# Building the dispatch-spreading constants (`dT` clear and `both` selector) on GpSimd at kernel start instead of on VectorE mid-kernel

A Trainium2 kernel in raw Bass, reviewed for correctness before it was run.

## The reference

~~~python
import numpy as np
import jax
import jax.numpy as jnp
def _softmax(x, axis=-1):
    return jax.nn.softmax(x, axis=axis)
def _gelu(x):
    return jax.nn.gelu(x, approximate=True)
def _silu(x):
    return jax.nn.silu(x)
def _sigmoid(x):
    return jax.nn.sigmoid(x)
def _layernorm(x, axis=-1, eps=1e-05):
    m = jnp.mean(x, axis=axis, keepdims=True)
    v = jnp.var(x, axis=axis, keepdims=True)
    return (x - m) / jnp.sqrt(v + eps)
def _scatter_add(tgt, idx, src, axis=0):
    return tgt.at[idx].add(src)
def _segment_sum(src, seg, n):
    return jax.ops.segment_sum(src, seg, n)
kernel_name = 'mk_vit_tower_d1_tok_img256_r4_5933b8'
def setup_inputs(seed: int=0):
    np.random.seed(seed)
    _w = jnp.asarray
    def _rec_inputs():
        import jax
        import jax.numpy as jnp
        _rk = jax.random.key(seed)
        x = -0.0003702 + 0.999946 * jax.random.normal(jax.random.fold_in(_rk, 1), (64, 1, 96, 96), jnp.float32)
        return x
    x = _rec_inputs()
    def _L0_tok_setup():
        import jax, jax.numpy as jnp
        import numpy as np
        PH, PW = (64, 25)
        SH, SW = (64, 12)
        def _unfold(x, ph, pw, sh, sw):
            B, C, H, W = x.shape
            nh = (H - ph) // sh + 1
            nw = (W - pw) // sw + 1
            rows = jnp.arange(nh)[:, None] * sh + jnp.arange(ph)[None, :]
            cols = jnp.arange(nw)[:, None] * sw + jnp.arange(pw)[None, :]
            p = x[:, :, rows, :]
            p = p[:, :, :, :, cols]
            p = jnp.transpose(p, (0, 2, 4, 1, 3, 5))
            return p.reshape(B, nh * nw, C * ph * pw)
        key = jax.random.key(seed)
        kx, kw = jax.random.split(key, 2)
        x = jax.random.normal(kx, (64, 1, 64, 1000), dtype=jnp.float32)
        in_dim = 1 * PH * PW
        weight = jax.random.normal(kw, (in_dim, 64), dtype=jnp.float32) / np.sqrt(in_dim).astype(np.float32)
        bias = jnp.zeros((64,), dtype=jnp.float32)
        return {'x': x, 'weight': weight, 'bias': bias}
    _L0_tok_all = _L0_tok_setup()
    _L0_tok_in = {k: v for k, v in _L0_tok_all.items() if k in ('weight', 'bias')}
    del _L0_tok_all
    def _L0_attn_setup():
        import jax, jax.numpy as jnp
        import numpy as np
        SEQ_LEN = 512
        EMBED_DIM = 64
        BATCH = 8
        LN_EPS = 1e-05
        def _layernorm(x, g, b):
            mu = jnp.mean(x, axis=-1, keepdims=True)
            var = jnp.mean(jnp.square(x - mu), axis=-1, keepdims=True)
            return (x - mu) * jax.lax.rsqrt(var + LN_EPS) * g + b
        key = jax.random.key(seed)
        ks = jax.random.split(key, 8)
        C = EMBED_DIM
        x = jax.random.normal(ks[0], (BATCH, SEQ_LEN, C), dtype=jnp.float32)
        qkv_w = jax.random.normal(ks[1], (C, 3 * C), dtype=jnp.float32) * 0.02
        qkv_b = jnp.zeros((3 * C,), dtype=jnp.float32)
        proj_w = jax.random.normal(ks[2], (C, C), dtype=jnp.float32) * 0.02
        proj_b = jnp.zeros((C,), dtype=jnp.float32)
        ln1_g = jnp.ones((C,), dtype=jnp.float32)
        ln1_b = jnp.zeros((C,), dtype=jnp.float32)
        ln2_g = jnp.ones((C,), dtype=jnp.float32)
        ln2_b = jnp.zeros((C,), dtype=jnp.float32)
        bias_table = jax.random.truncated_normal(ks[3], -2.0, 2.0, (2 * SEQ_LEN - 1,), dtype=jnp.float32) * 0.02
        scale = jnp.asarray(1.0 / np.sqrt(C), dtype=jnp.float32)
        return {'x': x, 'ln1_g': ln1_g, 'ln1_b': ln1_b, 'qkv_w': qkv_w, 'qkv_b': qkv_b, 'bias_table': bias_table, 'scale': scale, 'proj_w': proj_w, 'proj_b': proj_b, 'ln2_g': ln2_g, 'ln2_b': ln2_b}
    _L0_attn_all = _L0_attn_setup()
    _L0_attn_in = {k: v for k, v in _L0_attn_all.items() if k in ('ln1_g', 'ln1_b', 'qkv_w', 'qkv_b', 'bias_table', 'scale', 'proj_w', 'proj_b', 'ln2_g', 'ln2_b')}
    del _L0_attn_all
    def _L0_ffn_setup():
        import jax, jax.numpy as jnp
        import numpy as np
        D_MODEL = 64
        N_EXPERTS = 16
        HIDDEN = 128
        SCALE = 0.02
        key = jax.random.key(seed)
        ks = jax.random.split(key, 5)
        x = jax.random.normal(ks[0], (4, 2048, D_MODEL), dtype=jnp.float32)
        gate_w = jax.random.normal(ks[1], (D_MODEL, N_EXPERTS), dtype=jnp.float32) * SCALE
        gate_b = jnp.zeros((N_EXPERTS,), dtype=jnp.float32)
        w1 = jax.random.normal(ks[2], (N_EXPERTS, D_MODEL, HIDDEN), dtype=jnp.float32) * SCALE
        w2 = jax.random.normal(ks[3], (N_EXPERTS, D_MODEL, HIDDEN), dtype=jnp.float32) * SCALE
        w3 = jax.random.normal(ks[4], (N_EXPERTS, HIDDEN, D_MODEL), dtype=jnp.float32) * SCALE
        return {'x': x, 'gate_w': gate_w, 'gate_b': gate_b, 'w1': w1, 'w2': w2, 'w3': w3}
    _L0_ffn_all = _L0_ffn_setup()
    _L0_ffn_in = {k: v for k, v in _L0_ffn_all.items() if k in ('gate_w', 'gate_b', 'w1', 'w2', 'w3')}
    del _L0_ffn_all
    return {'x': x, 'L0_tok_weight': _L0_tok_in['weight'], 'L0_tok_bias': _L0_tok_in['bias'], 'L0_attn_ln1_g': _L0_attn_in['ln1_g'], 'L0_attn_ln1_b': _L0_attn_in['ln1_b'], 'L0_attn_qkv_w': _L0_attn_in['qkv_w'], 'L0_attn_qkv_b': _L0_attn_in['qkv_b'], 'L0_attn_bias_table': _L0_attn_in['bias_table'], 'L0_attn_scale': _L0_attn_in['scale'], 'L0_attn_proj_w': _L0_attn_in['proj_w'], 'L0_attn_proj_b': _L0_attn_in['proj_b'], 'L0_attn_ln2_g': _L0_attn_in['ln2_g'], 'L0_attn_ln2_b': _L0_attn_in['ln2_b'], 'L0_ffn_gate_w': _L0_ffn_in['gate_w'], 'L0_ffn_gate_b': _L0_ffn_in['gate_b'], 'L0_ffn_w1': _L0_ffn_in['w1'], 'L0_ffn_w2': _L0_ffn_in['w2'], 'L0_ffn_w3': _L0_ffn_in['w3']}
def reference(x, L0_tok_weight, L0_tok_bias, L0_attn_ln1_g, L0_attn_ln1_b, L0_attn_qkv_w, L0_attn_qkv_b, L0_attn_bias_table, L0_attn_scale, L0_attn_proj_w, L0_attn_proj_b, L0_attn_ln2_g, L0_attn_ln2_b, L0_ffn_gate_w, L0_ffn_gate_b, L0_ffn_w1, L0_ffn_w2, L0_ffn_w3):
    import jax
    import jax.numpy as jnp
    def _L0_tok_ref(x, weight, bias):
        import jax, jax.numpy as jnp
        import numpy as np
        PH, PW = (64, 25)
        SH, SW = (64, 12)
        def _unfold(x, ph, pw, sh, sw):
            B, C, H, W = x.shape
            nh = (H - ph) // sh + 1
            nw = (W - pw) // sw + 1
            rows = jnp.arange(nh)[:, None] * sh + jnp.arange(ph)[None, :]
            cols = jnp.arange(nw)[:, None] * sw + jnp.arange(pw)[None, :]
            p = x[:, :, rows, :]
            p = p[:, :, :, :, cols]
            p = jnp.transpose(p, (0, 2, 4, 1, 3, 5))
            return p.reshape(B, nh * nw, C * ph * pw)
        p = _unfold(x, PH, PW, SH, SW)
        return jax.nn.gelu(jnp.einsum('bnk,kd->bnd', p, weight) + bias, approximate=False)
    def _L0_attn_ref(x, ln1_g, ln1_b, qkv_w, qkv_b, bias_table, scale, proj_w, proj_b, ln2_g, ln2_b):
        import jax, jax.numpy as jnp
        import numpy as np
        SEQ_LEN = 512
        EMBED_DIM = 64
        BATCH = 8
        LN_EPS = 1e-05
        def _layernorm(x, g, b):
            mu = jnp.mean(x, axis=-1, keepdims=True)
            var = jnp.mean(jnp.square(x - mu), axis=-1, keepdims=True)
            return (x - mu) * jax.lax.rsqrt(var + LN_EPS) * g + b
        B, N, C = x.shape
        h = _layernorm(x, ln1_g, ln1_b)
        qkv = h @ qkv_w + qkv_b
        q, k, v = jnp.split(qkv, 3, axis=-1)
        coords = jnp.arange(N)
        rel_idx = coords[None, :] - coords[:, None] + (N - 1)
        rel_bias = bias_table[rel_idx]
        attn = jnp.einsum('bnc,bmc->bnm', q, k) + rel_bias
        attn = jax.nn.softmax(attn, axis=-1) * scale
        out = jnp.einsum('bnm,bmc->bnc', attn, v)
        out = out @ proj_w + proj_b
        out = _layernorm(out, ln2_g, ln2_b)
        return out
    def _L0_ffn_ref(x, gate_w, gate_b, w1, w2, w3):
        import jax, jax.numpy as jnp
        import numpy as np
        D_MODEL = 64
        N_EXPERTS = 16
        HIDDEN = 128
        SCALE = 0.02
        n_experts = w1.shape[0]
        logits = jnp.einsum('bsd,de->bse', x, gate_w) + gate_b
        probs = jax.nn.softmax(logits, axis=-1)
        top_probs, top_idx = jax.lax.top_k(probs, 2)
        top_probs = top_probs / jnp.sum(top_probs, axis=-1, keepdims=True)
        dispatch = jnp.sum(jax.nn.one_hot(top_idx, n_experts, dtype=x.dtype) * top_probs[..., None], axis=-2)
        h1 = jnp.einsum('bsd,edh->bseh', x, w1)
        h2 = jnp.einsum('bsd,edh->bseh', x, w2)
        hidden = jax.nn.silu(h1) * h2
        expert_out = jnp.einsum('bseh,eho->bseo', hidden, w3)
        return jnp.einsum('bseo,bse->bso', expert_out, dispatch)
    h = _L0_tok_ref(x, L0_tok_weight, L0_tok_bias)
    h = h + _L0_attn_ref(_layernorm(h, axis=-1), L0_attn_ln1_g, L0_attn_ln1_b, L0_attn_qkv_w, L0_attn_qkv_b, L0_attn_bias_table, L0_attn_scale, L0_attn_proj_w, L0_attn_proj_b, L0_attn_ln2_g, L0_attn_ln2_b)
    h = h + _L0_ffn_ref(_layernorm(h, axis=-1), L0_ffn_gate_w, L0_ffn_gate_b, L0_ffn_w1, L0_ffn_w2, L0_ffn_w3)
    return h
_drawn_inputs = setup_inputs
def setup_inputs(seed=0):
    import zlib
    import numpy as np
    out = dict(_drawn_inputs(seed))
    spreads = {'L0_tok_bias': (0.0, 0.1),
     'L0_attn_ln1_g': (1.0, 0.6),
     'L0_attn_ln1_b': (0.0, 0.8),
     'L0_attn_qkv_b': (0.0, 0.455),
     'L0_attn_proj_b': (0.0, 0.1),
     'L0_attn_ln2_g': (1.0, 0.2),
     'L0_attn_ln2_b': (0.0, 0.1),
     'L0_ffn_gate_b': (0.0, 0.8)}
    factors = {'L0_attn_qkv_w': 4.601,
     'L0_attn_bias_table': 8.0,
     'L0_attn_proj_w': 2.842,
     'L0_ffn_gate_w': 8.0,
     'L0_ffn_w1': 8.0,
     'L0_ffn_w2': 8.0,
     'L0_ffn_w3': 8.0}
    for name, (base, spread) in spreads.items():
        noise = np.random.default_rng([zlib.crc32(name.encode()), seed]).standard_normal(out[name].shape)
        drawn = base * np.exp(spread * noise) if base else spread * noise
        out[name] = jnp.asarray(drawn.astype(out[name].dtype))
    for name, factor in factors.items():
        out[name] = (out[name] * factor).astype(out[name].dtype)
    return out
~~~

## The kernel before

This version passed the check below.

~~~python
from contextlib import ExitStack
import concourse.bass as bass
from concourse import mybir
ALU = mybir.AluOpType
ACT = mybir.ActivationFunctionType
F32 = mybir.dt.float32
F32R = mybir.dt.float32r
U32 = mybir.dt.uint32
AX_X = mybir.AxisListType.X
IMAGES, SIDE = 64, 96
PH, PW, STRIDE = 64, 25, 12
SEQ = (SIDE - PW) // STRIDE + 1
C = 64
COLS = STRIDE * (SEQ - 1) + PW
HCOLS = (COLS + 1) // 2
HSTEP = STRIDE // 2
TAPS = (PW + 1) // 2
TILE_IMAGES = 16
TOK = TILE_IMAGES * SEQ
TILES = IMAGES // TILE_IMAGES
CHUNK = 2
CHUNKS = TILES // CHUNK
CTOK = CHUNK * TOK
ALL = TILES * TOK
MASKED = -1.0e30
EXPERTS, HIDDEN, TOP = 16, 128, 2
GROUP = EXPERTS
EPS = 1e-5
FFN_COLS = 2 * GROUP * HIDDEN + GROUP * C
WARM = 8
BLOCKS = SEQ + 1
TCOLS = TILE_IMAGES * BLOCKS
H0_COL = 256
F = (2, 3, 5, 2)
KEEP, KEEP1 = 12, 2
PAIRS = EXPERTS // 2
LOW_ROW = 32
UPS = ([(0, p) for p in range(6)] + [(1, 0), (0, 6), (1, 1), (0, 7)] + [(1, p) for p in range(2, PAIRS)])
SMALL, SMALL_COLS = {}, 0
for _name, _rows, _n in (("tokb", 128, 1), ("ln1_b", C, 1), ("ln1_g", C, 1), ("scale", TOK, 1), ("qkv", C + 1, 3 * C),
                         ("proj", C + 1, C), ("ln2_g", C + 1, C), ("ln2_b", TOK, C), ("rel", TOK, SEQ),
                         ("gate_w", 128, EXPERTS), ("gate_b", 1, EXPERTS)):
    SMALL[_name] = (_rows, SMALL_COLS, _n)
    SMALL_COLS += _n
def vit_tower(nc, img_in, tokw_in, small_in, ffn_in, out):
    with ExitStack() as ctx:
        def sb(name, shape, dt=F32):
            return ctx.enter_context(nc.sbuf_tensor(name, shape, dt))
        def bank(name):
            return ctx.enter_context(nc.psum_tensor(name, [128, 512], F32))
        def two_banks(name):
            return ctx.enter_context(nc.psum_tensor(name, [128, 2, 512], F32))
        def sem(name):
            return ctx.enter_context(nc.semaphore(name))
        ps_up = [two_banks("ps_c"), two_banks("ps_a")]
        ps_c, ps_a = [[pair[:, c, :] for c in range(CHUNKS)] for pair in ps_up]
        ps_b = [bank(f"ps_b{c}") for c in range(CHUNKS)]
        ps_p = bank("ps_p")
        ps_d = bank("ps_d")
        ps_y = ps_d
        ps_o = [ps_p, ps_d]
        img = sb("img", [128, IMAGES, HCOLS])
        tokw = sb("tokw", [128, TAPS, C])
        small = sb("small", [128, SMALL_COLS])
        warm = sb("warm", [128, 512], mybir.dt.bfloat16)
        ident = sb("ident", [128, 128])
        fold2 = sb("fold2", [128, C])
        half_neg = sb("half_neg", [128, TILES])
        lnL = sb("lnL", [C + 1, C + 1])
        wT = sb("wT", [C, 3, C + 1])
        G = sb("G", [C + 1, C + 1])
        projm = sb("projm", [C + 1, 1])
        projX = sb("projX", [C + 1, 2 * C])
        VW = sb("VW", [C + 1, 2 * C])
        relmask = sb("relmask", [TOK, TOK])
        ones_row = sb("ones_row", [1, TOK])
        iota16 = sb("iota16", [TOK, EXPERTS])
        tokw2 = sb("tokw2", [128, HSTEP, 2, C])
        pre = sb("pre", [128, CHUNKS, CTOK])
        h0 = sb("h0", [TOK, TILES, C])
        h0b = sb("h0b", [TOK, TILES, C])
        y = sb("y", [TOK, TILES, C])
        yT = sb("yT", [C + 1, ALL])
        Z = sb("Z", [C + 1, ALL])
        V = sb("V", [TOK + 1, TILES, 2 * C])
        P = sb("P", [TOK, TILES, TOK + 1])
        PT = sb("PT", [TOK + 1, TILES, TOK])
        h1 = sb("h1", [TOK, TILES, C])
        x3 = sb("x3", [TOK, TILES, 2, C])
        xT = sb("xT", [128, ALL])
        stats = sb("stats", [TOK, 3, TILES, 6])
        mv = sb("mv", [TOK, 3, TILES, 2])
        ve = sb("ve", [TOK, 3, TILES])
        rstd = sb("rstd", [TOK, 3, TILES])
        nmax = sb("nmax", [TOK, TILES])
        eps_sum2 = sb("eps_sum2", [TOK, TILES])
        top8 = sb("top8", [TOK, TILES, 8])
        idx8 = sb("idx8", [TOK, TILES, 8], U32)
        gap = sb("gap", [TOK, TILES])
        tnh = sb("tnh", [TOK, TILES])
        wtop = sb("wtop", [TOK, TILES, TOP])
        hot = sb("hot", [TOK, TILES, TOP, EXPERTS])
        disp = sb("disp", [TOK, TILES, EXPERTS])
        dT = sb("dT", [LOW_ROW + EXPERTS, ALL], F32R)
        both = sb("both", [LOW_ROW + EXPERTS, PAIRS, 2, C], F32R)
        xd = sb("xd", [128, PAIRS, ALL])
        w12 = sb("w12", [128, 2, EXPERTS, HIDDEN])
        w3 = sb("w3", [128, EXPERTS * C])
        sil = sb("sil", [HIDDEN, PAIRS, 2, ALL])
        hid = sb("hid", [HIDDEN, PAIRS, 2, ALL])
        ysum = sb("ysum", [128, ALL])
        res = sb("res", [TOK, TILES, C])
        def part(name):
            rows, c0, n = SMALL[name]
            return small[0:rows, c0:c0 + n]
        tokb, lnb, g1col, qkvR, projR, g2row, b2row, scale_c, rel_rows, gate_w, gate_row = (
            part(n) for n in ("tokb", "ln1_b", "ln1_g", "qkv", "proj", "ln2_g", "ln2_b", "scale", "rel",
                              "gate_w", "gate_b"))
        def pair_of_taps(r0, r1):
            return tokw[:, 0:2 * HSTEP, :].rearrange("p (h r) d -> p r h d", h=2)[:, r0:r1, :, :]
        def blocks_of(c):
            return ps_a[c][:, 0:CHUNK * TCOLS].rearrange("p (b n) -> p b n", n=BLOCKS)
        def in_tokens(rows):
            return rows.rearrange("p (b n) -> p b n", n=SEQ)
        def up_weights(i, h, p):
            return w12[h * C:(h + 1) * C, i, h * PAIRS + p, :]
        def w3_of(e):
            return w3[:, e * C:(e + 1) * C]
        s_tokw, s_small, s_out = sem("s_tokw"), sem("s_small"), sem("s_out")
        s_img = [sem(f"s_img{t}") for t in range(TILES)]
        s_w, s_w3 = [sem("s_w1"), sem("s_w2")], sem("s_w3")
        warm_ready = sem("warm_ready")
        pool_const = sem("pool_const")
        ident_ready = sem("ident_ready")
        mask_ready = sem("mask_ready")
        half_ready = sem("half_ready")
        ones_ready = sem("ones_ready")
        fold_ready = sem("fold_ready")
        lnL_ready = sem("lnL_ready")
        projX_ready = sem("projX_ready")
        wT_psum, wT_ready = sem("wT_psum"), sem("wT_ready")
        GV_psum, GV_ready = sem("GV_psum"), sem("GV_ready")
        tokw2_ready, conv_done = sem("tokw2_ready"), sem("conv_done")
        upper_ready, lower_ready = sem("upper_ready"), sem("lower_ready")
        h0_psum, h0_done = sem("h0_psum"), sem("h0_done")
        ve_ready, rstd_ready = sem("ve_ready"), sem("rstd_ready")
        h0b_ready = sem("h0b_ready")
        y_ready, yT_psum, yT_ready = sem("y_ready"), sem("yT_psum"), sem("yT_ready")
        Z_psum, Z_ready, V_psum, V_ready = sem("Z_psum"), sem("Z_ready"), sem("V_psum"), sem("V_ready")
        score_done, max_ready, exp_done = sem("score_done"), sem("max_ready"), sem("exp_done")
        PT_psum, PT_ready = sem("PT_psum"), sem("PT_ready")
        attn_done, h1_ready, x3_ready = sem("attn_done"), sem("h1_ready"), sem("x3_ready")
        xT_psum, xT_ready = sem("xT_psum"), sem("xT_ready")
        logit_done, gap_ready, tanh_done = sem("logit_done"), sem("gap_ready"), sem("tanh_done")
        disp_ready, dT_psum, dT_high, dT_ready = sem("disp_ready"), sem("dT_psum"), sem("dT_high"), sem("dT_ready")
        both_ready, D_psum, xd_ready = sem("both_ready"), sem("D_psum"), sem("xd_ready")
        gates_up, silu_done = sem("gates_up"), sem("silu_done")
        values_up, hid_ready = sem("values_up"), sem("hid_ready")
        down_done, ysum_ready = sem("down_done"), sem("ysum_ready")
        res_psum, res_ready = sem("res_psum"), sem("res_ready")
        dve_step = sem("dve_step")
        pool_step = sem("pool_step")
        out_dst = out.rearrange("(t i) n d -> (i n) t d", t=TILES)
        block = ctx.enter_context(nc.Block())
        @block.sync
        def _(sp):
            def tile_in(t):
                b = slice(t * TILE_IMAGES, (t + 1) * TILE_IMAGES)
                sp.dma_start(img[:, b, :], img_in[t]).then_inc(s_img[t], 16)
            sp.dma_start(tokw[:], tokw_in).then_inc(s_tokw, 16)
            for t in range(CHUNK):
                tile_in(t)
            sp.dma_start(small[:], small_in).then_inc(s_small, 16)
            for t in range(CHUNK, TILES):
                tile_in(t)
            sp.wait_ge(s_img[TILES - 1], 16)
            for i in range(2):
                c0 = i * EXPERTS * HIDDEN
                sp.dma_start(w12[:, i, :, :], ffn_in[0, :, c0:c0 + EXPERTS * HIDDEN].rearrange(
                    "k (e h) -> k e h", e=EXPERTS)).then_inc(s_w[i], 16)
            sp.dma_start(w3[:], ffn_in[0, :, 2 * EXPERTS * HIDDEN:FFN_COLS]).then_inc(s_w3, 16)
            sp.wait_ge(res_ready, CHUNKS)
            sp.dma_start(out_dst, res[:]).then_inc(s_out, 16)
            sp.wait_ge(s_out, 16)
        @block.gpsimd
        def _(pool):
            n_step = [0]
            def link(ins):
                n_step[0] += 1
                ins.then_inc(pool_step, 1)
                pool.wait_ge(pool_step, n_step[0])
            nc.gpsimd.memset(half_neg[:], -0.5).then_inc(half_ready, 1)
            link(nc.gpsimd.memset(ident[:], 0.0))
            nc.gpsimd.affine_select(out=ident[:], in_=ident[:], compare_op=ALU.not_equal, fill=1.0, base=0,
                                    pattern=[[-1, 128]], channel_multiplier=1).then_inc(ident_ready, 1)
            nc.gpsimd.memset(ones_row[:], 1.0).then_inc(ones_ready, 1)
            pool.wait_ge(s_small, 16)
            rel_b = rel_rows.rearrange("p (a j) -> p a j", a=1).to_broadcast([TOK, TILE_IMAGES, SEQ])
            mask3 = relmask[:].rearrange("p (b j) -> p b j", j=SEQ)
            link(nc.gpsimd.affine_select(out=mask3, in_=rel_b, compare_op=ALU.is_ge, fill=MASKED, base=0,
                                         pattern=[[-SEQ, TILE_IMAGES], [0, SEQ]], channel_multiplier=1))
            nc.gpsimd.affine_select(out=mask3, in_=mask3, compare_op=ALU.is_ge, fill=MASKED, base=SEQ - 1,
                                    pattern=[[SEQ, TILE_IMAGES], [0, SEQ]], channel_multiplier=-1
                                    ).then_inc(mask_ready, 1)
            nc.gpsimd.iota(iota16[:], pattern=[[1, EXPERTS]], base=0, channel_multiplier=0,
                           allow_small_or_imprecise_dtypes=True).then_inc(pool_const, 1)
            def power(k, c, n):
                pool.wait_ge(ve_ready, n)
                t = slice(c * CHUNK, (c + 1) * CHUNK)
                nc.gpsimd.tensor_tensor(rstd[:, k, t], ve[:, k, t], half_neg[0:TOK, t],
                                        ALU.pow).then_inc(rstd_ready, 1)
            for n, (k, c) in enumerate(LN_ORDER):
                power(k, c, n + 1)
        @block.scalar
        def _(act):
            nc.scalar.preload_act_table(ACT.Gelu)
            act.wait_ge(s_tokw, 16)
            nc.scalar.copy(tokw2[:, HSTEP // 2:HSTEP, :, :], pair_of_taps(HSTEP // 2, HSTEP)).then_inc(tokw2_ready, 1)
            act.wait_ge(s_small, 16)
            for c in range(CHUNKS):
                act.wait_ge(conv_done, c + 1)
                nc.scalar.activation(in_tokens(pre[0:C, c, :]), blocks_of(c)[0:C, :, 0:SEQ], ACT.Identity,
                                     bias=tokb[0:C, :]).then_inc(upper_ready, 1)
                if c:
                    nc.scalar.copy(in_tokens(pre[C:128, c, :]), blocks_of(c)[C:128, :, 1:BLOCKS]
                                   ).then_inc(lower_ready, 1)
                act.wait_ge(h0_psum, c + 1)
                nc.scalar.activation(h0[:, c * CHUNK:(c + 1) * CHUNK, :],
                                     ps_a[c][0:TOK, H0_COL:H0_COL + CHUNK * C].rearrange("p (t d) -> p t d", t=CHUNK),
                                     ACT.Gelu).then_inc(h0_done, 1)
            nc.scalar.preload_act_table(ACT.Exp)
            for c in range(CHUNKS):
                t0 = c * CHUNK
                act.wait_ge(max_ready, c + 1)
                for t in range(CHUNK):
                    nc.scalar.activation(P[:, t0 + t, 0:TOK], ps_c[c][0:TOK, t * TOK:(t + 1) * TOK], ACT.Exp,
                                         bias=nmax[:, t0 + t:t0 + t + 1],
                                         accum_out=P[:, t0 + t, TOK:TOK + 1]).then_inc(exp_done, 1)
                act.wait_ge(V_psum, c + 1)
                nc.scalar.copy(V[0:TOK, t0:t0 + CHUNK, :], ps_b[c][0:TOK, 0:CHUNK * 2 * C].rearrange(
                    "p (t n) -> p t n", t=CHUNK)).then_inc(V_ready, 1)
            nc.scalar.preload_act_table(ACT.Silu)
            for c in range(CHUNKS):
                act.wait_ge(xT_psum, c + 1)
                nc.scalar.copy(xT[:, c * CTOK:(c + 1) * CTOK], ps_b[c][:, 0:CTOK]).then_inc(xT_ready, 1)
            for p in range(PAIRS):
                act.wait_ge(gates_up, p + 1)
                nc.scalar.activation(sil[:, p, :, :], ps_up[slot_of(0, p)][:, :, 0:ALL], ACT.Silu
                                     ).then_inc(silu_done, 1)
                if p == 1:
                    act.wait_ge(gap_ready, 1)
                    nc.scalar.activation(tnh[:], gap[:], ACT.Tanh, scale=0.5).then_inc(tanh_done, 1)
                if p == 3:
                    act.wait_ge(dT_psum, 1)
                    act.wait_ge(both_ready, 3)
                    nc.scalar.copy(dT[0:EXPERTS, :], ps_p[0:EXPERTS, 0:ALL]).then_inc(dT_high, 1)
            act.wait_ge(down_done, 1)
            for c in range(CHUNKS):
                cols = slice(c * CTOK, (c + 1) * CTOK)
                nc.scalar.copy(ysum[:, cols], ps_y[:, cols]).then_inc(ysum_ready, 1)
        @block.vector
        def _(dve):
            n_step = [0]
            def step(*instructions):
                for ins in instructions:
                    n_step[0] += 1
                    ins.then_inc(dve_step, 1)
            def caught_up():
                dve.wait_ge(dve_step, n_step[0])
            def link(*instructions):
                step(*instructions)
                caught_up()
            nc.vector.memset(warm[:], 0.0).then_inc(warm_ready, 1)
            nc.vector.memset(lnL[C:C + 1, 0:C], 0.0).then_inc(lnL_ready, 1)
            nc.vector.memset(lnL[C:C + 1, C:C + 1], 1.0).then_inc(lnL_ready, 1)
            nc.vector.memset(yT[C:C + 1, :], 1.0).then_inc(lnL_ready, 1)
            dve.wait_ge(ident_ready, 1)
            nc.vector.tensor_tensor(fold2[:], ident[:, 0:C], ident[:, C:128], ALU.add).then_inc(fold_ready, 1)
            dve.wait_ge(s_tokw, 16)
            nc.vector.tensor_copy(tokw2[:, 0:HSTEP // 2, :, :], pair_of_taps(0, HSTEP // 2)).then_inc(tokw2_ready, 1)
            dve.wait_ge(s_small, 16)
            nc.vector.tensor_copy(lnL[0:C, C:C + 1], lnb).then_inc(lnL_ready, 1)
            nc.vector.tensor_scalar(lnL[0:C, 0:C], ident[0:C, 0:C], g1col, None, ALU.mult
                                    ).then_inc(lnL_ready, 1)
            link(nc.vector.tensor_reduce(projm[:], projR, AX_X, ALU.add))
            link(nc.vector.tensor_scalar(projm[:], projm[:], 1.0 / C, None, ALU.mult))
            link(nc.vector.tensor_scalar(projX[:, 0:C], projR, projm[:, 0:1], None, ALU.subtract))
            nc.vector.tensor_tensor(projX[:, C:2 * C], projX[:, 0:C], g2row, ALU.mult).then_inc(projX_ready, 1)
            dve.wait_ge(projX_ready, 1)
            nc.vector.tensor_copy(V[TOK:TOK + 1, :, :], projX[C:C + 1, :].rearrange("p (a n) -> p a n", a=1)
                                  .to_broadcast([1, TILES, 2 * C])).then_inc(GV_ready, 1)
            dve.wait_ge(conv_done, 1)
            nc.vector.tensor_copy(in_tokens(pre[C:128, 0, :]), blocks_of(0)[C:128, :, 1:BLOCKS]).then_inc(lower_ready, 1)
            dve.wait_ge(wT_psum, 1)
            nc.vector.tensor_copy(wT[:], ps_p[0:C, 0:3 * (C + 1)].rearrange("p (i n) -> p i n", i=3)
                                  ).then_inc(wT_ready, 1)
            def bn(sources, k, c):
                t0 = c * CHUNK
                link(*[nc.vector.bn_stats(stats[:, k, t0 + t, :], sources[t]) for t in range(CHUNK)])
                link(*[nc.vector.bn_aggr(mv[:, k, t0 + t, :], stats[:, k, t0 + t, :]) for t in range(CHUNK)])
            def normal_stats(k, c, sources, mul, add):
                t0 = c * CHUNK
                bn(sources, k, c)
                nc.vector.tensor_scalar(ve[:, k, t0:t0 + CHUNK], mv[:, k, t0:t0 + CHUNK, 1], mul, add,
                                        ALU.mult, ALU.add).then_inc(ve_ready, 1)
            def h0_of(c):
                return [h0[:, c * CHUNK + t, :] for t in range(CHUNK)]
            def spread_consts():
                nc.vector.memset(dT[:].bitcast(F32), 0.0).then_inc(both_ready, 1)
                link(nc.vector.memset(both[:].bitcast(F32), 0.0))
                for r in (0, LOW_ROW):
                    one_hot = ident[r:r + EXPERTS, r:r + EXPERTS].rearrange("k (h p a) -> k p h a", h=2, a=1)
                    nc.vector.tensor_copy(both[r:r + EXPERTS, :, :, :], one_hot.to_broadcast([EXPERTS, PAIRS, 2, C])
                                          ).then_inc(both_ready, 1)
            def copy_maps():
                dve.wait_ge(GV_psum, 1)
                nc.vector.tensor_copy(G[:], ps_d[0:C + 1, 0:C + 1]).then_inc(GV_ready, 1)
                nc.vector.tensor_scalar(VW[:], ps_d[0:C + 1, 128:128 + 2 * C], scale_c[0:C + 1, :], None, ALU.mult
                                        ).then_inc(GV_ready, 1)
            def stats_in(c):
                dve.wait_ge(h0_done, c + 1)
                normal_stats(0, c, h0_of(c), 1.0 + EPS, EPS * EPS)
                for t in range(CHUNK):
                    nc.vector.tensor_tensor(h0b[:, c * CHUNK + t, :], h0_of(c)[t], b2row, ALU.add).then_inc(h0b_ready, 1)
            def norm_in(c):
                dve.wait_ge(rstd_ready, LN_ORDER.index((0, c)) + 1)
                for t in range(CHUNK):
                    g = c * CHUNK + t
                    nc.vector.tensor_scalar(y[:, g, :], h0_of(c)[t], mv[:, 0, g, 0:1], rstd[:, 0, g:g + 1],
                                            ALU.subtract, ALU.mult).then_inc(y_ready, 1)
            def copy_yT(c):
                dve.wait_ge(yT_psum, c + 1)
                nc.vector.tensor_copy(yT[0:C, c * CTOK:(c + 1) * CTOK], ps_a[c][0:C, 256:256 + CTOK]
                                      ).then_inc(yT_ready, 1)
            def copy_Z(c):
                dve.wait_ge(Z_psum, c + 1)
                nc.vector.tensor_copy(Z[:, c * CTOK:(c + 1) * CTOK], ps_a[c][0:C + 1, 0:CTOK]).then_inc(Z_ready, 1)
            def row_max(c):
                t0 = c * CHUNK
                dve.wait_ge(score_done, c + 1)
                nc.vector.tensor_reduce(nmax[:, t0:t0 + CHUNK],
                                        ps_c[c][0:TOK, 0:CTOK].rearrange("p (t m) -> p t m", t=CHUNK),
                                        AX_X, ALU.max, negate=True).then_inc(max_ready, 1)
            def square_sums(c):
                t = slice(c * CHUNK, (c + 1) * CHUNK)
                dve.wait_ge(exp_done, CHUNK * (c + 1))
                step(nc.vector.scalar_tensor_tensor(eps_sum2[:, t], P[:, t, TOK], EPS, P[:, t, TOK],
                                                    ALU.mult, ALU.mult))
            def copy_PT(c):
                t0 = c * CHUNK
                dve.wait_ge(PT_psum, c + 1)
                nc.vector.tensor_copy(PT[:, t0:t0 + CHUNK, :], ps_a[c][0:TOK + 1, 0:CTOK].rearrange(
                    "p (t m) -> p t m", t=CHUNK)).then_inc(PT_ready, 1)
            def attn_of(c):
                return [ps_o[c][0:TOK, t * 2 * C:t * 2 * C + 2 * C] for t in range(CHUNK)]
            def stats_out(c):
                dve.wait_ge(attn_done, c + 1)
                t0 = c * CHUNK
                bn([v[:, 0:C] for v in attn_of(c)], 1, c)
                nc.vector.tensor_tensor(ve[:, 1, t0:t0 + CHUNK], mv[:, 1, t0:t0 + CHUNK, 1],
                                        eps_sum2[:, t0:t0 + CHUNK], ALU.add).then_inc(ve_ready, 1)
            def residual(c):
                t0 = c * CHUNK
                dve.wait_ge(h0b_ready, CHUNK * (c + 1))
                dve.wait_ge(rstd_ready, LN_ORDER.index((1, c)) + 1)
                step(*[nc.vector.scalar_tensor_tensor(h1[:, t0 + t, :], attn_of(c)[t][:, C:2 * C],
                                                      rstd[:, 1, t0 + t:t0 + t + 1], h0b[:, t0 + t, :],
                                                      ALU.mult, ALU.add) for t in range(CHUNK)])
            def stats_x(c):
                t0 = c * CHUNK
                caught_up()
                normal_stats(2, c, [h1[:, t0 + t, :] for t in range(CHUNK)], 1.0, EPS)
            def norm_x(c):
                dve.wait_ge(rstd_ready, LN_ORDER.index((2, c)) + 1)
                for t in range(CHUNK):
                    g = c * CHUNK + t
                    nc.vector.tensor_scalar(x3[:, g, :, :], h1[:, g:g + 1, :].to_broadcast([TOK, 2, C]),
                                            mv[:, 2, g, 0:1], rstd[:, 2, g:g + 1], ALU.subtract, ALU.mult
                                            ).then_inc(x3_ready, 1)
            stats_in(0)
            copy_maps()
            norm_in(0)
            copy_yT(0)
            stats_in(1)
            copy_Z(0)
            norm_in(1)
            row_max(0)
            copy_yT(1)
            square_sums(0)
            copy_Z(1)
            copy_PT(0)
            row_max(1)
            stats_out(0)
            square_sums(1)
            copy_PT(1)
            residual(0)
            stats_out(1)
            stats_x(0)
            residual(1)
            stats_x(1)
            norm_x(0)
            norm_x(1)
            spread_consts()
            def weigh(p):
                dve.wait_ge(D_psum, p + 1)
                nc.vector.tensor_tensor(xd[:, p, :], ps_b[p % 2][:, 0:ALL], xT[:], ALU.mult).then_inc(xd_ready, 1)
            def hidden(p):
                dve.wait_ge(values_up, p + 1)
                dve.wait_ge(silu_done, p + 1)
                nc.vector.tensor_tensor(hid[:, p, :, :], ps_up[slot_of(1, p)][:, :, 0:ALL], sil[:, p, :, :], ALU.mult
                                        ).then_inc(hid_ready, 1)
            dve.wait_ge(logit_done, 1)
            lg = ps_p[0:TOK, 0:TILES * EXPERTS].rearrange("p (t e) -> p t e", t=TILES)
            link(*[nc.vector.max(top8[:, t, :], lg[:, t, :]) for t in range(TILES)])
            nc.vector.tensor_tensor(gap[:], top8[:, :, 0], top8[:, :, 1], ALU.subtract).then_inc(gap_ready, 1)
            link(*[nc.vector.max_index(idx8[:, t, :], top8[:, t, :], lg[:, t, :]) for t in range(TILES)])
            dve.wait_ge(pool_const, 1)
            step(*[nc.vector.tensor_tensor(
                hot[:, :, k, :],
                iota16[:].rearrange("p (a e) -> p a e", a=1).to_broadcast([TOK, TILES, EXPERTS]),
                idx8[:, :, k:k + 1].to_broadcast([TOK, TILES, EXPERTS]), ALU.is_equal) for k in range(TOP)])
            dve.wait_ge(tanh_done, 1)
            link(nc.vector.tensor_scalar(wtop[:, :, 0], tnh[:], 0.5, 0.5, ALU.mult, ALU.add),
                 nc.vector.tensor_scalar(wtop[:, :, 1], tnh[:], -0.5, 0.5, ALU.mult, ALU.add))
            link(*[nc.vector.tensor_tensor(hot[:, :, k, :], hot[:, :, k, :],
                                           wtop[:, :, k:k + 1].to_broadcast([TOK, TILES, EXPERTS]), ALU.mult)
                   for k in range(TOP)])
            nc.vector.tensor_tensor(disp[:], hot[:, :, 0, :], hot[:, :, 1, :], ALU.add).then_inc(disp_ready, 1)
            dve.wait_ge(dT_high, 1)
            nc.vector.tensor_tensor(dT[LOW_ROW:LOW_ROW + EXPERTS, :], ps_p[0:EXPERTS, 0:ALL],
                                    dT[0:EXPERTS, :].bitcast(F32), ALU.subtract).then_inc(dT_ready, 1)
            weigh(0)
            weigh(1)
            weigh(2)
            for p in range(PAIRS):
                hidden(p)
                if p + 3 < PAIRS:
                    weigh(p + 3)
            for c in range(CHUNKS):
                t0 = c * CHUNK
                dve.wait_ge(res_psum, c + 1)
                nc.vector.tensor_tensor(res[:, t0:t0 + CHUNK, :],
                                        ps_c[c][0:TOK, 0:CHUNK * C].rearrange("p (t d) -> p t d", t=CHUNK),
                                        h1[:, t0:t0 + CHUNK, :], ALU.add).then_inc(res_ready, 1)
        @block.tensor
        def _(pe):
            mm = nc.tensor.matmul
            def keep_clock(n, free_bank, columns=512):
                for _ in range(n):
                    mm(free_bank[:, 0:columns], warm[:, 0:128], warm[:, 0:columns], start=True, stop=True)
            pe.wait_ge(warm_ready, 1)
            keep_clock(WARM, ps_b[1])
            def fold_maps():
                pe.wait_ge(lnL_ready, 5)
                for i in range(3):
                    last = mm(ps_p[0:C, i * (C + 1):(i + 1) * (C + 1)], qkvR[:, i * C:(i + 1) * C], lnL[:],
                              start=True, stop=True)
                last.then_inc(wT_psum, 1)
            def join_maps():
                pe.wait_ge(wT_ready, 1)
                pe.wait_ge(projX_ready, 1)
                mm(ps_d[0:C + 1, 0:C + 1], wT[:, 0, :], wT[:, 1, :], start=True, stop=True)
                mm(ps_d[0:C + 1, 128:128 + 2 * C], wT[:, 2, :], projX[0:C, :], start=True, stop=True
                   ).then_inc(GV_psum, 1)
            def conv(t):
                pe.wait_ge(s_img[t], 16)
                c, k = divmod(t, CHUNK)
                images = slice(t * TILE_IMAGES, (t + 1) * TILE_IMAGES)
                out3 = blocks_of(c)[:, k * TILE_IMAGES:(k + 1) * TILE_IMAGES, :]
                for r in range(HSTEP):
                    last = mm(out3, tokw2[:, r, :, :].rearrange("p h d -> p (h d)"),
                              img[:, images, r:r + HSTEP * SEQ + 1:HSTEP], start=(r == 0), stop=(r == HSTEP - 1))
                    if r == 0:
                        j = 2 * HSTEP
                        mm(out3[0:C, :, 0:SEQ], tokw[0:C, j, :], img[0:C, images, j:j + HSTEP * (SEQ - 1) + 1:HSTEP],
                           start=False, stop=False)
                return last
            def to_tokens(c):
                pe.wait_ge(upper_ready, c + 1)
                pe.wait_ge(lower_ready, c + 1)
                for t in range(CHUNK):
                    last = mm(ps_a[c][0:TOK, H0_COL + t * C:H0_COL + (t + 1) * C], pre[:, c, t * TOK:(t + 1) * TOK],
                              fold2[:], start=True, stop=True)
                last.then_inc(h0_psum, 1)
            def y_to_T(c):
                pe.wait_ge(y_ready, CHUNK * (c + 1))
                for t in range(CHUNK):
                    last = nc.tensor.transpose(ps_a[c][0:C, 256 + t * TOK:256 + (t + 1) * TOK],
                                               y[:, c * CHUNK + t, :], ident[0:TOK, 0:TOK])
                last.then_inc(yT_psum, 1)
            def project(c):
                cols = slice(c * CTOK, (c + 1) * CTOK)
                pe.wait_ge(yT_ready, c + 1)
                mm(ps_a[c][0:C + 1, 0:CTOK], G[:], yT[:, cols], start=True, stop=True).then_inc(Z_psum, 1)
            def values(c):
                for t in range(CHUNK):
                    tok = slice(c * CTOK + t * TOK, c * CTOK + (t + 1) * TOK)
                    last = mm(ps_b[c][0:TOK, t * 2 * C:(t + 1) * 2 * C], yT[:, tok], VW[:], start=True, stop=True)
                last.then_inc(V_psum, 1)
            def scores(c):
                pe.wait_ge(Z_ready, c + 1)
                for t in range(CHUNK):
                    tok = slice(c * CTOK + t * TOK, c * CTOK + (t + 1) * TOK)
                    last = mm(ps_c[c][0:TOK, t * TOK:(t + 1) * TOK], Z[:, tok], yT[:, tok],
                              start=False, stop=(t == CHUNK - 1), skip_group_check=True)
                last.then_inc(score_done, 1)
            def P_to_T(c):
                pe.wait_ge(exp_done, CHUNK * (c + 1))
                for t in range(CHUNK):
                    last = nc.tensor.transpose(ps_a[c][0:TOK + 1, t * TOK:(t + 1) * TOK], P[:, c * CHUNK + t, :],
                                               ident[0:TOK, 0:TOK])
                last.then_inc(PT_psum, 1)
            def attend(c):
                pe.wait_ge(PT_ready, c + 1)
                pe.wait_ge(V_ready, c + 1)
                for t in range(CHUNK):
                    last = mm(ps_o[c][0:TOK, t * 2 * C:(t + 1) * 2 * C], PT[:, c * CHUNK + t, :],
                              V[:, c * CHUNK + t, :], start=True, stop=True)
                last.then_inc(attn_done, 1)
            def x_to_T(c):
                pe.wait_ge(x3_ready, CHUNK * (c + 1))
                for t in range(CHUNK):
                    last = nc.tensor.transpose(ps_b[c][:, t * TOK:(t + 1) * TOK],
                                               x3[:, c * CHUNK + t, :, :].rearrange("p a d -> p (a d)"),
                                               ident[0:TOK, 0:TOK])
                last.then_inc(xT_psum, 1)
            pe.wait_ge(tokw2_ready, 2)
            conv(0)
            conv(1).then_inc(conv_done, 1)
            conv(2)
            fold_maps()
            pe.wait_ge(fold_ready, 1)
            to_tokens(0)
            conv(3).then_inc(conv_done, 1)
            join_maps()
            to_tokens(1)
            pe.wait_ge(GV_ready, 3)
            y_to_T(0)
            pe.wait_ge(mask_ready, 1)
            for c in range(CHUNKS):
                two = relmask[:].rearrange("p (a m) -> p a m", a=1).to_broadcast([TOK, CHUNK, TOK])
                mm(ps_c[c][0:TOK, 0:CTOK].rearrange("p (t m) -> p t m", t=CHUNK), ident[0:TOK, 0:TOK], two,
                   start=True, stop=False, skip_group_check=True)
            project(0)
            values(0)
            keep_clock(F[0], ps_d, 256)
            scores(0)
            keep_clock(F[1], ps_d, 256)
            y_to_T(1)
            keep_clock(F[2], ps_d, 256)
            project(1)
            P_to_T(0)
            keep_clock(F[3], ps_d, 256)
            scores(1)
            attend(0)
            values(1)
            P_to_T(1)
            attend(1)
            keep_clock(KEEP, ps_c[0])
            x_to_T(0)
            keep_clock(KEEP1, ps_c[0])
            x_to_T(1)
            def logits(c):
                if c == 0:
                    gate_b4 = gate_row.rearrange("p (a e) -> p a e", a=1).to_broadcast([1, TILES, EXPERTS])
                    mm(ps_p[0:TOK, 0:TILES * EXPERTS].rearrange("p (t e) -> p t e", t=TILES), ones_row[:], gate_b4,
                       start=True, stop=False, skip_group_check=True)
                for t in range(c * CHUNK, (c + 1) * CHUNK):
                    last = mm(ps_p[0:TOK, t * EXPERTS:(t + 1) * EXPERTS],
                              xT[0:C, t * TOK:(t + 1) * TOK], gate_w[0:C, :],
                              start=False, stop=(t == TILES - 1), skip_group_check=True)
                if c == CHUNKS - 1:
                    last.then_inc(logit_done, 1)
            def slot_free(i, p):
                k = UPS.index((i, p))
                if k >= 2:
                    was, q = UPS[k - 2]
                    pe.wait_ge(hid_ready if was else silu_done, q + 1)
            def up(i, p, cols=slice(0, ALL)):
                slot_free(i, p)
                if i == 1:
                    pe.wait_ge(xd_ready, p + 1)
                for h in range(2):
                    rows = slice(h * C, (h + 1) * C)
                    last = mm(ps_up[slot_of(i, p)][:, h, cols], up_weights(i, h, p),
                              xT[rows, cols] if i == 0 else xd[rows, p, cols], start=True, stop=True)
                if cols.stop == ALL:
                    last.then_inc(values_up if i else gates_up, 1)
            def down(p):
                pe.wait_ge(hid_ready, p + 1)
                for h in range(2):
                    last = mm(ps_y[h * C:(h + 1) * C, 0:ALL], w3_of(h * PAIRS + p), hid[:, p, h, :],
                              start=(p == 0), stop=(p == PAIRS - 1))
                if p == PAIRS - 1:
                    last.then_inc(down_done, 1)
            def dispatch_to_T():
                pe.wait_ge(disp_ready, 1)
                for t in range(TILES):
                    last = nc.tensor.transpose(ps_p[0:EXPERTS, t * TOK:(t + 1) * TOK], disp[:, t, :],
                                               ident[0:TOK, 0:TOK])
                last.then_inc(dT_psum, 1)
            def spread(p):
                pe.wait_ge(dT_ready, 1)
                if p >= 2:
                    pe.wait_ge(xd_ready, p - 1)
                mm(ps_b[p % 2][:, 0:ALL], both[:, p, :, :].rearrange("k h c -> k (h c)"), dT[:],
                   start=True, stop=True).then_inc(D_psum, 1)
            pe.wait_ge(ones_ready, 1)
            pe.wait_ge(s_w[0], 16)
            for c in range(CHUNKS):
                cols = slice(c * CTOK, (c + 1) * CTOK)
                pe.wait_ge(xT_ready, c + 1)
                logits(c)
                up(0, 0, cols)
            for p in range(1, 5):
                up(0, p)
            dispatch_to_T()
            up(0, 5)
            spread(0)
            spread(1)
            pe.wait_ge(s_w[1], 16)
            up(1, 0)
            spread(2)
            up(0, 6)
            spread(3)
            up(1, 1)
            up(0, 7)
            pe.wait_ge(s_w3, 16)
            for p in range(2, PAIRS, 2):
                for q in (p, p + 1):
                    if q + 2 < PAIRS:
                        spread(q + 2)
                    up(1, q)
                down(p - 2)
                down(p - 1)
            down(PAIRS - 2)
            down(PAIRS - 1)
            pe.wait_ge(fold_ready, 1)
            for c in range(CHUNKS):
                pe.wait_ge(ysum_ready, c + 1)
                for k in range(CHUNK):
                    t = c * CHUNK + k
                    last = mm(ps_c[c][0:TOK, k * C:(k + 1) * C], ysum[:, t * TOK:(t + 1) * TOK], fold2[:],
                              start=True, stop=True)
                last.then_inc(res_psum, 1)
def slot_of(i, p):
    return UPS.index((i, p)) % 2
LN_ORDER = [(0, 0), (0, 1), (1, 0), (1, 1), (2, 0), (2, 1)]
_OUT = (IMAGES, SEQ, C)
def kernel(**inputs):
    import numpy as np
    from concourse import bacc
    from concourse.bass_utils import run_bass_kernel_spmd
    a = {k.replace("L0_", ""): np.asarray(v) for k, v in inputs.items()}
    def by_parity(v):
        odd = np.concatenate([v[..., 1::2], np.zeros_like(v[..., :1])], axis=-1)
        return v[..., 0::2], odd
    rows = a["x"][:, 0, 0:PH, 0:COLS].reshape(TILES, TILE_IMAGES, PH, COLS).transpose(0, 2, 1, 3)
    img = np.concatenate(by_parity(rows), axis=1)
    taps = a["tok_weight"].reshape(PH, PW, C).transpose(0, 2, 1)
    tokw = np.concatenate(by_parity(taps), axis=0).transpose(0, 2, 1)
    table = a["attn_bias_table"]
    rel = np.stack([table[SEQ - 1 - i:2 * SEQ - 1 - i] for i in range(SEQ)])
    pieces = {
        "tokb": np.tile(a["tok_bias"], 2)[:, None],
        "ln1_b": a["attn_ln1_b"][:, None],
        "ln1_g": a["attn_ln1_g"][:, None],
        "scale": np.broadcast_to(a["attn_scale"], (TOK, 1)),
        "qkv": np.concatenate([a["attn_qkv_w"], a["attn_qkv_b"][None]]),
        "proj": np.concatenate([a["attn_proj_w"], a["attn_proj_b"][None]]),
        "ln2_g": np.broadcast_to(a["attn_ln2_g"], (C + 1, C)),
        "ln2_b": np.broadcast_to(a["attn_ln2_b"], (TOK, C)),
        "rel": np.tile(rel, (TILE_IMAGES, 1)),
        "gate_w": np.tile(a["ffn_gate_w"], (2, 1)),
        "gate_b": a["ffn_gate_b"][None],
    }
    small = np.zeros((128, SMALL_COLS), np.float32)
    for name, (n, c0, cols) in SMALL.items():
        small[0:n, c0:c0 + cols] = pieces[name]
    groups = EXPERTS // GROUP
    up = np.stack([a["ffn_w1"], a["ffn_w2"]]).reshape(2, groups, GROUP, C, HIDDEN).transpose(1, 3, 0, 2, 4)
    up = np.tile(up.reshape(groups, C, 2 * GROUP * HIDDEN), (1, 2, 1))
    down = a["ffn_w3"].reshape(groups, GROUP, HIDDEN, C).transpose(0, 2, 1, 3).reshape(groups, HIDDEN, GROUP * C)
    ffn = np.concatenate([up, down], axis=2)
    nc = bacc.Bacc("TRN2", target_bir_lowering=False, num_devices=1)
    arrays, args = {}, []
    for name, v in (("img", img), ("tokw", tokw), ("small", small), ("ffn", ffn)):
        arrays[f"in_{name}"] = np.ascontiguousarray(v)
        args.append(nc.dram_tensor(f"in_{name}", v.shape, F32, kind="ExternalInput").ap())
    args.append(nc.dram_tensor("out_dram", _OUT, F32, kind="ExternalOutput").ap())
    vit_tower(nc, *args)
    r = run_bass_kernel_spmd(nc, [arrays], core_ids=[0])
    return r.results[0]["out_dram"]
~~~

## The change

The zero fill of `dT` and the construction of the one-hot selector `both` depend only on `ident`, yet they ran on VectorE between the last layer norm and the routing work. The change moves these four instructions to GpSimd, right after it builds `ident` and `ones_row`. The same `both_ready` count tells ScalarE that the constants are in place. VectorE can then go straight from `norm_x(1)` to the router's top-2 selection.

~~~diff
--- before.py
+++ after.py
@@ -193,8 +193,16 @@
             link(nc.gpsimd.memset(ident[:], 0.0))
             nc.gpsimd.affine_select(out=ident[:], in_=ident[:], compare_op=ALU.not_equal, fill=1.0, base=0,
                                     pattern=[[-1, 128]], channel_multiplier=1).then_inc(ident_ready, 1)
             nc.gpsimd.memset(ones_row[:], 1.0).then_inc(ones_ready, 1)
+            nc.gpsimd.memset(dT[:].bitcast(F32), 0.0).then_inc(both_ready, 1)
+            link(nc.gpsimd.memset(both[:].bitcast(F32), 0.0))
+            pool.wait_ge(ident_ready, 1)
+            for r in (0, LOW_ROW):
+                one_hot = ident[r:r + EXPERTS, r:r + EXPERTS].rearrange("k (h p a) -> k p h a", h=2, a=1)
+                nc.gpsimd.tensor_copy(both[r:r + EXPERTS, :, :, :], one_hot.to_broadcast([EXPERTS, PAIRS, 2, C])
+                                      ).then_inc(both_ready, 1)
+            pool.wait_ge(both_ready, 3)
             pool.wait_ge(s_small, 16)
             rel_b = rel_rows.rearrange("p (a j) -> p a j", a=1).to_broadcast([TOK, TILE_IMAGES, SEQ])
             mask3 = relmask[:].rearrange("p (b j) -> p b j", j=SEQ)
             link(nc.gpsimd.affine_select(out=mask3, in_=rel_b, compare_op=ALU.is_ge, fill=MASKED, base=0,
@@ -304,15 +312,8 @@
                 nc.vector.tensor_scalar(ve[:, k, t0:t0 + CHUNK], mv[:, k, t0:t0 + CHUNK, 1], mul, add,
                                         ALU.mult, ALU.add).then_inc(ve_ready, 1)
             def h0_of(c):
                 return [h0[:, c * CHUNK + t, :] for t in range(CHUNK)]
-            def spread_consts():
-                nc.vector.memset(dT[:].bitcast(F32), 0.0).then_inc(both_ready, 1)
-                link(nc.vector.memset(both[:].bitcast(F32), 0.0))
-                for r in (0, LOW_ROW):
-                    one_hot = ident[r:r + EXPERTS, r:r + EXPERTS].rearrange("k (h p a) -> k p h a", h=2, a=1)
-                    nc.vector.tensor_copy(both[r:r + EXPERTS, :, :, :], one_hot.to_broadcast([EXPERTS, PAIRS, 2, C])
-                                          ).then_inc(both_ready, 1)
             def copy_maps():
                 dve.wait_ge(GV_psum, 1)
                 nc.vector.tensor_copy(G[:], ps_d[0:C + 1, 0:C + 1]).then_inc(GV_ready, 1)
                 nc.vector.tensor_scalar(VW[:], ps_d[0:C + 1, 128:128 + 2 * C], scale_c[0:C + 1, :], None, ALU.mult
@@ -399,9 +400,8 @@
             residual(1)
             stats_x(1)
             norm_x(0)
             norm_x(1)
-            spread_consts()
             def weigh(p):
                 dve.wait_ge(D_psum, p + 1)
                 nc.vector.tensor_tensor(xd[:, p, :], ps_b[p % 2][:, 0:ALL], xT[:], ALU.mult).then_inc(xd_ready, 1)
             def hidden(p):
~~~

## The check

The check is the build for the chip, then a run in the instruction-level simulator with its race detector on. The run must end, and the outputs must be finite and agree with the reference within bounds. The ways it can end:

A. it passes
B. a data race: two accesses to the same memory (SBUF, PSUM or DRAM) that nothing orders, a PSUM bank conflict among them
C. a semaphore race: a wait that different increments can meet, or an increment or clear that is not ordered with a wait and can change what the wait sees
D. deadlock or hang: instructions wait on each other for ever, whether the build finds the cycle, the simulator stops, or the run times out
E. NaN or inf turns up in an output or on the way
F. wrong values: finite, but they differ from the reference by more than the check allows
G. a read of memory that was never written or still holds another tile's data, or an access out of bounds
H. the build refuses the kernel: no space, an operand or instruction that the hardware rules do not allow, or a check of the builder such as low-precision accumulation
I. the chip stops the program with an error

## The review, before the run

**Counts.**
- `both_ready` gets three increments, all now from GpSimd: the `dT` memset and the two `tensor_copy` calls. No VectorE increment remains, since the definition and the call of `spread_consts` are both gone. ScalarE's `act.wait_ge(both_ready, 3)` and the new `pool.wait_ge(both_ready, 3)` therefore need all three, and no smaller subset meets them.
- `pool_step`: the `ident` memset is 1, the `both` memset is 2 and the first mask select is 3. Each `link` waits for its own number before the next increment. Safe.
- `ident_ready` is still incremented once. GpSimd now waits for it as VectorE does.

**`both`.**
- The memset is linked, so it has landed before either copy overwrites rows 0–15 and 32–47.
- The copies read `ident[0:16,0:16]` and `ident[32:48,32:48]` after `pool.wait_ge(ident_ready, 1)`. That order matters because the Trainium skill's GPSIMD Engine Reference says consecutive Pool instructions are no barrier between the cores.
- The reader is PE's `spread`, which waits for `dT_ready` and not for `both_ready`. The chain is: both copies → `both_ready` 3 → ScalarE's `dT` copy → `dT_high` → VectorE's subtraction → `dT_ready` → PE. It is closed without relying on VectorE's old ownership.

**`dT`.**
- The GpSimd memset covers all 48 rows, including 16–31, which nothing else writes and the matmul reads.
- ScalarE writes rows 0–15 only after `both_ready` 3. VectorE writes rows 32–47 only after `dT_high`. Both are ordered after the memset.

**What VectorE loses.** The removed `link` also waited for all earlier `dve_step` increments.
- `residual(1)` is the last unlinked `step` before it. `stats_x(1)` starts with `caught_up()`, and its `bn` links again.
- `norm_x` reads `mv` after those links and `rstd` after `rstd_ready`.
- `x3` is handed over by `x3_ready`. The next VectorE work waits for `logit_done`, which follows it.
- `h1` in the final add is covered by the same `caught_up`.

No access depended on the removed wait.

**What ScalarE loses.** `both_ready` no longer tells it anything about VectorE. Its read of `ps_p` at `p == 3` is ordered by `dT_psum`, which follows `disp_ready`, and that follows the linked `max_index` reads of the same bank. No PSUM conflict appears.

**Deadlock.** The new GpSimd block waits only on its own increments. The mask, the iota and the `power` calls start later, but nothing that GpSimd waits for before the mask depends on PE. PE's `mask_ready` wait is merely met later. The order of `power` against `LN_ORDER` is unchanged.

**Shapes and layout.** `ALL` is 384, so the memset is `[48, 384]`. Each copy is `[16, 8, 2, 64]` from a source with free steps 1, 8 and 0, so a partition plus three free dimensions, as before. Starts at partitions 0 and 32 match on input and output. GpSimd touches no PSUM here. Allocations are unchanged, and nothing aliases `dT` or `both` earlier in the kernel.

**Numerics.** The selector holds only 0 and 1, which float32r represents exactly. The high and low split of `dT` is untouched.

**Performance only.** GpSimd and VectorE share an SBUF port pair, as the Trainium skill's SBUF page describes. The early work may delay either engine, but it does not change results.

**Least trusted place.** `nc.gpsimd.tensor_copy(both[r:r + EXPERTS, :, :, :], ...)` writes a float32r output from a float32 input on GpSimd. VectorE had this form accepted, but no GpSimd instruction in the earlier version wrote float32r. A builder rule on that dtype would refuse the kernel. Nothing in the code or the rules at hand says there is one. The memsets avoid the question by their `bitcast(F32)`.

Chances: A 88%, B 2%, C 1%, D 1%, E 0.5%, F 1%, G 0.5%, H 5%, I 1%.

Forecast: A

## The result

The version passed the check. It also gave the right result on a Trainium2 chip.

## An earlier try

An earlier version of this change failed with a data race:

~~~text
RaceCondition: Serialization hazard (Pool instruction with Q7 core 0 reading SBUF partitions 32-47 then Pool instruction with Q7 core 2 reading SBUF partitions 32-47): the earlier instruction is Pool instruction #13 and engine Pool is only synchronized with Pool instructions through #11 when the current instruction issues; two Q7 cores both reading, or both writing, the same 16 SBUF partitions at the same time can corrupt data and hang the Pool engine (seen on trn2 hardware). Make the Pool engine wait for the earlier instruction's completion before it issues the current one.
Earlier instruction:
I-79 :  PL TensorCopy out=[dt.float32r@both_set+32768:[[1024, 16], [1, 1024]]] in=[dt.float32@ident_set+4128:[[128, 16], [1, 8], [8, 2], [0, 64]]]  update:S[both_ready]++1
Current instruction:
I-81 :  PL TensorScalarAffineSelect out=[dt.float32@relmask_set:[[96, 96], [1, 96]]] in=[R[Pool_val_-246811958_82], dt.float32@small_set+388:[[426, 96], [0, 16], [1, 6]]] base=0 pattern=[[-6, 16], [0, 6]] channel_multiplier=1 compare_op=AluOpType.is_ge fill_value=nan  update:S[pool_step]++1
~~~

From that version to this one:

~~~diff
--- before.py
+++ after.py
@@ -201,6 +201,7 @@
                 one_hot = ident[r:r + EXPERTS, r:r + EXPERTS].rearrange("k (h p a) -> k p h a", h=2, a=1)
                 nc.gpsimd.tensor_copy(both[r:r + EXPERTS, :, :, :], one_hot.to_broadcast([EXPERTS, PAIRS, 2, C])
                                       ).then_inc(both_ready, 1)
+            pool.wait_ge(both_ready, 3)
             pool.wait_ge(s_small, 16)
             rel_b = rel_rows.rearrange("p (a j) -> p a j", a=1).to_broadcast([TOK, TILE_IMAGES, SEQ])
             mask3 = relmask[:].rearrange("p (b j) -> p b j", j=SEQ)
~~~

## Which parts matter

Each of these was run through the same check:

- the change without its part at lines 197 to 197 (from `pool.wait_ge(s_small, 16)`) of the kernel before: deadlocked ("DeadlockException: Deadlock detected! / simulate(): machine quiescent with 20 timeline(s) still parked — deadlock: /   core 0 I-138: parked on SemWait { wait: SyncWait { sync_type: semaphore, id: 156, ant_name: Some("both_ready"), wait_mode: sem_ge_imm, wait_value: Some(3), wait_reg: None }, receive_overhead_ns: 8 }")
- the change without its part at lines 308 to 314 (from `def spread_consts():`) of the kernel before: passed the check

## Why

**The GpSimd hand-over to the mask.** This is the place where an earlier try failed. It had the same new block but lacked `pool.wait_ge(both_ready, 3)`. The detector named the copy with output offset 32768. A row of `both` is 1024 elements, so this is the trip with `r = 32`. The detector said that Q7 core 0 reads partitions 32–47 there, and that core 2 reads the same partitions in the first mask select.

The two instructions share no tensor: one reads `ident`, the other reads `small`. The hazard is that two cores both read the same 16 partitions at once.

The mask select spans 96 partitions from 0, so core 2 has its usual rows 32–47. The copy covers only 16 partitions from 32, and the message gives them to core 0. The likely reading is that cores are counted from an instruction's first partition. The single message fits that but does not prove it.

The message also says that Pool was synchronised only through #11, while the second copy is #13. If waits are not numbered, #12 is the copy with `r = 0` and #11 is the `both` memset, which its `link` waits for. The later `pool.wait_ge(ident_ready, 1)` waits for an older Pool instruction, and nothing before the select waited for either copy. `pool.wait_ge(s_small, 16)` stood between copy and select in that try too, but it waits for a DMA and orders no Pool work. In this version the full count of 3 needs the `dT` memset and both copies, so nothing from the block is in flight when the select issues.

**Inside the block.** The second copy also writes partitions 32–47, which the memset of `both` writes across 48 partitions. `link(nc.gpsimd.memset(both[:].bitcast(F32), 0.0))` makes that memset complete before either copy. `pool.wait_ge(ident_ready, 1)` orders the build of `ident` before the reads. The detector did not object to these places in the earlier try. Versions without that link or that wait were not run.

**Readers.** ScalarE waits with `act.wait_ge(both_ready, 3)`, then increments `dT_high`. VectorE's subtraction increments `dT_ready`, and `spread` waits for that. So the matmul sees finished `both` rows and a cleared `dT`, rows 16–31 included.

**Counts.** With the GpSimd insertion left out and the VectorE call gone, nothing increments `both_ready`, and the run deadlocked on that semaphore at 3. Only ScalarE's wait remains in that version. The holder is absent rather than late: no engine has the increments further on in its code.

Leaving the definition of `spread_consts` in place passed, because nothing calls it. That run shows only that the deletion is cosmetic. Keeping the call as well, so that two engines build the constants and the count reaches 6, was not run.

**Dtype.** The `tensor_copy` on GpSimd with a float32r output was built and simulated, and the result on the chip was right.

**Not settled.** The gain in time is not shown. Neither is what the racing try would have done on a chip.

## On a chip

A simulator pass leaves open timing-dependent behaviour of the eight Q7 cores; the tool message says such overlaps can corrupt data and hang the Pool engine, as seen on trn2 hardware. This version also gave the right result on a Trainium2 chip, while a chip run of the earlier try is not shown.

## The review in hindsight

The forecast was right, and the steps on counts and on the chain from `both_ready` through `dT_ready` to `spread` hold. The deadlock with the insertion left out agrees with the count: all three increments come from the new block.

There is one real gap. The review treated `pool.wait_ge(both_ready, 3)` only as a count to be met and never asked what it protects. It cited the rule that consecutive Pool instructions are no barrier, but applied it only to `ident`, where one instruction reads what another wrote. The step from the copies to the mask select was not examined, although the earlier try failed exactly there.

The code gave a reason to look: the slice `ident[r:r + EXPERTS, r:r + EXPERTS]` with `r = 32` starts a 16-partition instruction away from partition 0, while the next instruction covers 96 partitions from 0. That the first runs on core 0 could not be read from the code alone.

The place named as least trusted, the float32r output, turned out harmless.

## What to carry to other kernels

When work moves to GpSimd, check each instruction against the Pool instructions around it by partition range, not only by tensor. The detector refused two instructions on unrelated tensors because different Q7 cores read the same 16 partitions. Be most careful where an instruction on a short partition range that starts above 0 stands next to one that starts at 0, and wait for the first one's own completion. A wait between them on the semaphore of an unrelated DMA does not do this. When the producer of a semaphore moves, count its increments again on the new engine: with the new producer left out, the run deadlocked.
